# A change to a kernel

A Trainium2 kernel in raw Bass. Each change is traced through the code before it is run; then its result is given, and at the end why.

## The inputs

From the reference program:

~~~python
kernel_name = 'mk_decoder_preln_d1_seqx_r4_41ae4d'
~~~

The reference program's inputs, by name, type and shape:

~~~text
x: float32 [8, 512, 256]
ctx_1024: float32 [8, 64, 256]
mask_SxS2_ik1: int32 [512, 64]
L0_attn_w_q: float32 [16, 64, 256]
L0_attn_w_k: float32 [16, 64, 256]
L0_attn_w_v: float32 [16, 64, 256]
L0_attn_w_o: float32 [1024, 256]
L0_xattn_Wq: float32 [256, 256]
L0_xattn_bq: float32 [256]
L0_xattn_Wk: float32 [256, 256]
L0_xattn_bk: float32 [256]
L0_xattn_Wv: float32 [256, 256]
L0_xattn_bv: float32 [256]
L0_ffn_w1_w: float32 [1024, 256]
L0_ffn_w1_s: float32 [1024]
L0_ffn_w2_w: float32 [1024, 256]
L0_ffn_w2_s: float32 [1024]
L0_ffn_h1_w: float32 [1024, 1024]
L0_ffn_h1_s: float32 [1024]
L0_ffn_h2_w: float32 [1024, 1024]
L0_ffn_h2_s: float32 [1024]
L0_ffn_w3_w: float32 [256, 1024]
L0_ffn_w3_s: float32 [256]
~~~

## The kernel

This version passes the check below. Parts that the changes do not touch are left out, as marked.

~~~python
import concourse.bass as bass
from concourse import mybir
from contextlib import ExitStack
class Chan:
    def __init__(self, sem, step=1):
        self.sem, self.step, self.n = sem, step, 0
class Queues:
    def __init__(self):
        self.q = {k: [] for k in ("tensor", "vector", "scalar", "gpsimd", "sync")}
        self.seen = {k: {} for k in self.q}
    def wait(self, eng, events):
        for ev in events:
            if ev is None:
                continue
            ch, n = ev
            if self.seen[eng].get(ch, 0) < n:
                self.seen[eng][ch] = n
                self.q[eng].append(lambda e, ch=ch, n=n: e.wait_ge(ch.sem, n))
    def put(self, eng, fn, waits=(), sig=None):
        self.wait(eng, waits)
        if sig is None:
            self.q[eng].append(fn)
            return None
        sig.n += sig.step
        self.q[eng].append(lambda e: fn(e).then_inc(sig.sem, sig.step))
        return (sig, sig.n)
class Ring:
    def __init__(self, tiles):
        self.tiles, self.free, self.i = tiles, [[] for _ in tiles], -1
    def ready(self):
        return self.free[(self.i + 1) % len(self.tiles)] is not None
    def take(self):
        self.i += 1
        k = self.i % len(self.tiles)
        f, self.free[k] = self.free[k], None
        assert f is not None
        return k, self.tiles[k], f
B, T, C, H = 8, 512, 256, 16
NT = 4
S2 = 64
NEG = -1e30
DX, DN, DL, LAG = 2, 1, 1, 2
# ... lines 43 to 48 stand in the diff
    put = Q.put
    root = ExitStack()
    x1_d = nc.dram_tensor("x1_scratch", (B, T, C), f32, kind="Internal").ap()
    x2_d = nc.dram_tensor("x2_scratch", (B, T, C), f32, kind="Internal").ap()
    h_d = nc.dram_tensor("h_scratch", (B, 8, 128, T), f32, kind="Internal").ap()
    sems = {}
    def chan(name, step=1):
        if name not in sems:
            sems[name] = Chan(root.enter_context(nc.semaphore(name)), step)
        return sems[name]
    def dma(dst, src, name, waits=()):
        return put("sync", lambda e: e.dma_start(dst, src), waits, chan(name, 16))
    psum = [root.enter_context(nc.psum_tensor(f"bank{i}", [128, 512], f32)) for i in range(8)]
    def sbf(cx, name, shape, dt=f32):
        return cx.enter_context(nc.sbuf_tensor(name, shape, dt))
    ident = sbf(root, "ident", [128, 128])
    identr = sbf(root, "identr", [128, 128], f32r)
    s_c = chan("s_const")
    e0 = put("gpsimd", lambda e: e.memset(ident[:, :], 0.0), (), s_c)
    e_id = put("gpsimd", lambda e: e.affine_select(out=ident[:, :], in_=ident[:, :], compare_op=ALU.not_equal,
               fill=1.0, base=0, pattern=[[-1, 128]], channel_multiplier=1), [e0], s_c)
    e_idr = put("scalar", lambda e: e.activation(identr[:, :], ident[:, :], ACT.Copy), [e_id], chan("s_identr"))
    def copy(eng, dst, src, waits, sig, scale=1.0):
        if eng == "scalar":
            return put(eng, lambda e: e.activation(dst, src, ACT.Copy, scale=scale), waits, sig)
        return put(eng, lambda e: e.tensor_scalar(dst, src, scale, 1.0, ALU.mult, ALU.mult), waits, sig)
# ... lines 75 to 81 stand in the diff
            k, st, free = ring.take()
            e_ld = dma(st[:, 0:m], src[:, a:a + m], f"s_wld{k}", list(free) + list(waits))
            if scale != 1.0:
                e_ld = put("gpsimd", lambda e, st=st, m=m: e.tensor_scalar(
                    st[:, 0:m], st[:, 0:m], scale, 1.0, ALU.mult, ALU.mult), [e_ld], chan("s_wscale"))
            e_hi = copy(eng[0], dst_hi[:, a:a + m], st[:, 0:m], [e_ld] + list(waits), chan("s_whi_" + eng[0]))
            e_lo = minus(eng[1], dst_lo[:, a:a + m], st[:, 0:m], dst_hi[:, a:a + m], [e_hi],
# ... lines 89 to 95 stand in the diff
        return put("tensor", lambda e: e.matmul(dst, wlo, xhi, start=False, stop=last), (), sig)
    def layernorm(tag, x, xn, small, waits, free):
        st = small[:, :, 0:6]
        mv = small[:, :, 6:8]
        rs = small[:, :, 8:9]
        s = chan("s_ln")
        for t in range(NT):
            ev = put("vector", lambda e, t=t: e.bn_stats(st[:, t, :], x[:, t, :]), list(waits) + list(free), s)
        for t in range(NT):
            ev = put("vector", lambda e, t=t: e.bn_aggr(mv[:, t, :], st[:, t, :]), [ev], s)
        ev = put("vector", lambda e: e.tensor_scalar(rs, mv[:, :, 1:2], EPS, None, ALU.add), [ev], s)
        ev = put("gpsimd", lambda e: e.tensor_tensor(rs, rs, half[:, :].rearrange("p (t o) -> p t o", o=1), ALU.pow),
                 [ev, e_half], chan("s_rstd"))
        for t in range(NT):
            ev2 = put("vector", lambda e, t=t: e.tensor_scalar(xn[:, t, :], x[:, t, :], mv[:, t, 0:1], rs[:, t, :],
                      ALU.subtract, ALU.mult), [ev], s)
        return ev2
    def transpose_split(xn, e_xn, XT, free, ring, j, later=None, then=None):
        k, bank, bf = ring.take()
        for t in range(NT):
            ev = put("tensor", lambda e, t=t: e.transpose(bank[:, t * 128:t * 128 + 128],
                     xn[:, t, j * 128:j * 128 + 128], ident[:, :]), [e_xn, e_id] + list(bf),
                     chan("s_xnT") if t == NT - 1 else None)
        e_hi = copy("scalar", XT[:, 0, j, :], bank[:, :], [ev] + list(free), chan("s_xhi"))
        def rest():
            e_lo = minus("vector", XT[:, 1, j, :], bank[:, :], XT[:, 0, j, :], [e_hi] + list(free), chan("s_xlo"))
            ring.free[k] = [e_lo]
            if then:
                then(e_lo)
            return e_lo
        return later(1, rest) if later else rest()
    half = sbf(root, "half", [128, NT])
    e_half = put("gpsimd", lambda e: e.memset(half[:, :], -0.5), (), s_c)
    cx = ExitStack()
    cmask = sbf(cx, "cmask", [128, 128])
    cmaskr = sbf(cx, "cmaskr", [128, 128], f32r)
    e0 = put("gpsimd", lambda e: e.memset(cmask[:, :], 0.0), (), s_c)
    e0 = put("gpsimd", lambda e: e.affine_select(out=cmask[:, :], in_=cmask[:, :], compare_op=ALU.is_ge, fill=NEG,
             base=0, pattern=[[-1, 128]], channel_multiplier=1), [e0], s_c)
    e_cm = put("scalar", lambda e: e.activation(cmaskr[:, :], cmask[:, :], ACT.Copy), [e0], chan("s_identr"))
# ... lines 136 to 139 left out
    XTb = [sbf(cx, f"XT{i}", [128, 2, 2, 512], f32r) for i in range(2)]
    Kb = Ring([sbf(cx, f"K{i}", [128, 2, 512], f32r) for i in range(2)])
    Qb = Ring([sbf(cx, f"Qz{i}", [128, 2, 2, 512], f32r) for i in range(2)])
    Vb = Ring([sbf(cx, f"V{i}", [128, NT, 4, 256], f32r) for i in range(2)])
    Pb = Ring([sbf(cx, f"P{i}", [128, 1280]) for i in range(2)])
    PTb = Ring([sbf(cx, f"PT{i}", [128, 2, 1280], f32r) for i in range(2)])
    Yb = Ring([sbf(cx, f"Y{i}", [128, 2, 512], f32r) for i in range(4)])
    Yf = Ring([sbf(cx, "Yf0", [128, 512])])
    tmpb = Ring([sbf(cx, "ytmp", [128, 512])])
    xb = [sbf(cx, f"x{i}", [128, NT, 256]) for i in range(2)]
    xn = sbf(cx, "xn", [128, NT, 256])
    small = sbf(cx, "lnsmall", [128, NT, 9])
    stats = [sbf(cx, f"stats{i}", [128, 12]) for i in range(4)]
    stage = Ring([Pb.tiles[0][:, 0:1024], Pb.tiles[1][:, 0:1024], xb[1][:, :, :].rearrange("p t c -> p (t c)")])
    x_in = A["x"].rearrange("b (t p) c -> b p t c", p=128)
    x1_v = x1_d.rearrange("b (t p) c -> b p t c", p=128)
    x2_v = x2_d.rearrange("b (t p) c -> b p t c", p=128)
    out_v = out.rearrange("b (t p) c -> b p t c", p=128)
    Sr = Ring([psum[i] for i in (0, 1, 2)])
    Tr = Ring([psum[i] for i in (3, 4)])
    Or = Ring([psum[5]])
    Gr = Ring([psum[i] for i in (6, 7)])
    e_x = {0: dma(xb[0][:, :, :], x_in[0], "s_xld0")}
    flat = lambda w, i: w[:, i, :, :].rearrange("p k f -> p (k f)")
    e_wq = split_weight(stage, flat(Wq, 0), flat(Wq, 1), A["wq"], 2048, scale=0.125)
    e_wk = split_weight(stage, flat(Wk, 0), flat(Wk, 1), A["wk"], 2048)
    e_wv = split_weight(stage, flat(Wv, 0), flat(Wv, 1), A["wv"], 2048)
    e_wo = split_weight(stage, flat(Wo, 0), flat(Wo, 1), A["wo"], 2048)
    for i in range(2):
        Pb.free[i] = list(stage.free[i])
    e_x1free = list(stage.free[2])
    for i, q in enumerate(Qb.tiles):
        for a, (lo_p, hi_p) in enumerate(((64, 128), (0, 64))):
# ... lines 173 to 177 left out
    def defer(n, fn):
        due.append((slot[0] + n, fn))
# ... lines 180 to 183 left out
        for _, fn in now:
# ... lines 185 to 190 left out
        for _ in range(n):
# ... lines 192 to 200 left out
    e_XT, XT_free, e_xacc = {}, [[], []], {}
# ... lines 202 to 217 left out
    e_xn, e_st1 = {}, {}
    def proj(P, which):
        b, p = P // 8, P % 8
        def go():
            X = XTb[b % 2]
            until(lambda: len(e_XT.get(b, ())) == 2 and Gr.ready())
            W, ew = (Wq, e_wq) if which == "q" else (Wk, e_wk)
            k, bank, bf = Gr.take()
            fs = slice(p * 128, p * 128 + 128)
            for c in range(2):
                ev = mm3(bank[:, :], W[:, 0, c, fs], W[:, 1, c, fs], X[:, 0, c, :], X[:, 1, c, :],
                         c == 0, c == 1, list(bf) + e_XT[b] + ew, chan("s_qk") if c == 1 else None)
            if which == "k":
                kb, Kt, kf = Kb.take()
                e1 = copy("scalar", Kt[:, 0, :], bank[:, :], [ev] + list(kf), chan("s_qkhi"))
                def rest():
                    e2 = minus("vector", Kt[:, 1, :], bank[:, :], Kt[:, 0, :], [e1], chan("s_qklo"))
                    pairK[P] = (kb, Kt, e2)
                    Gr.free[k] = [e2]
            else:
                qb, Qt, qf = Qb.take()
                for a in range(2):
                    r = slice(64 * a, 64 * a + 64)
                    e1 = copy("scalar", Qt[r, a, 0, :], bank[r, :], [ev, e_qz] + list(qf), chan("s_qkhi"))
                def rest():
                    for a in range(2):
                        r = slice(64 * a, 64 * a + 64)
                        e2 = minus("vector", Qt[r, a, 1, :], bank[r, :], Qt[r, a, 0, :], [e1, e_qz] + list(qf),
                                   chan("s_qklo"))
                    pairQ[P] = (qb, Qt, e2)
                    Gr.free[k] = [e2]
            defer(1, rest)
            if P % 8 == 7 and which == "q":
                XT_free[b % 2] = [ev]
        return ((which, P), go)
    def vproj(Hf, t):
        b, hh = Hf // 2, Hf % 2
        def go():
            until(lambda: len(e_XT.get(b, ())) == 2 and Gr.ready() and Vb.ready() | (t > 0))
            if t == 0:
                halfV[Hf] = [*Vb.take(), None]
            kb, Vt, vf, _ = halfV[Hf]
            X = XTb[b % 2]
            k, bank, bf = Gr.take()
            ts = slice(t * 128, t * 128 + 128)
            fs = slice(hh * 512, hh * 512 + 512)
            for c in range(2):
                ev = mm3(bank[:, :], X[:, 0, c, ts], X[:, 1, c, ts], Wv[:, 0, c, fs], Wv[:, 1, c, fs],
                         c == 0, c == 1, list(bf) + e_XT[b] + e_wv, chan("s_v") if c == 1 else None)
            src = bank[:, :].rearrange("p (q a d) -> p q a d", q=4, a=2)
            v4 = Vt[:, t, :, :].rearrange("p q (s d) -> p q s d", d=64)
            e1 = copy("scalar", v4[:, :, 0:4:3, :], src, [ev] + list(vf), chan("s_vhi"))
            def rest():
                e2 = minus("vector", v4[:, :, 1:3, :], src, v4[:, :, 0:4:3, :], [e1] + list(vf), chan("s_vlo"))
                Gr.free[k] = [e2]
                halfV[Hf][3] = e2
            defer(1, rest)
        return (("v", Hf, t), go)
    Yslot = {}
    def oproj(Qr, tt):
        b = Qr // 4
        def go():
            until(lambda: 2 * Qr + 1 in Yslot and Gr.ready())
            k, bank, bf = Gr.take()
            for t in (2 * tt, 2 * tt + 1):
                o = bank[:, (t % 2) * 256:(t % 2) * 256 + 256]
                ts = slice(t * 128, t * 128 + 128)
                for i in range(2):
                    P = 2 * Qr + i
                    yk, Yt, ey = Yslot[P]
                    ev = mm3(o, Yt[:, 0, ts], Yt[:, 1, ts], Wo[:, 0, P % 8, :], Wo[:, 1, P % 8, :],
                             i == 0, i == 1, list(bf) + [ey] + e_wo, chan("s_o") if i == 1 else None)
            if tt == 1:
                for i in range(2):
                    Yb.free[Yslot[2 * Qr + i][0]] = [ev]
            xt = xb[b % 2][:, 2 * tt:2 * tt + 2, :].rearrange("p t c -> p (t c)")
            e2 = put("vector", lambda e: e.tensor_tensor(xt, xt, bank[:, :], ALU.add), [ev, e_xn[b]]
                     + ([e_xacc[b, tt]] if (b, tt) in e_xacc else []), chan("s_xacc"))
            Gr.free[k] = [e2]
            e_xacc[b, tt] = e2
            if Qr % 4 == 3 and tt == 1:
                e_st1[b] = dma(x1_v[b], xb[b % 2][:, :, :], f"s_x1st{b % 2}", [e2])
        return (("o", Qr, tt), go)
    OFF = {0: 0, 1: 512, 3: 896, 2: 1024}
    POFF = {3: 0, 2: 512, 1: 896, 0: 1152}
    hd = {}
    def scores(g, i):
        P, a = g // 2, g % 2
        if i == 3:
            need(("q", P)), need(("k", P))
            until(lambda: P in pairQ and P in pairK and Pb.ready())
            pk, Pt, pf = Pb.take()
# ... lines 310 to 314 left out
        k, bank, bf = Sr.take()
# ... lines 316 to 319 left out
        ev = put("tensor", lambda e: e.matmul(bank[:, n - 128:n], identr[:, :], cmaskr[:, :], start=False,
                 stop=True), [e_idr, e_cm], chan("s_S"))
# ... lines 322 to 324 left out
        st = stats[g % 4]
        e1 = put("vector", lambda e: e.tensor_reduce(st[:, i:i + 1], bank[:, 0:n], AX.X, ALU.max, negate=True),
                 [ev] + ([hd[g - 4]["norm"][0]] if g >= 4 else []), chan("s_max"))
        _, Pt, pf = d["P"]
        def rest():
            e2 = put("scalar", lambda e: e.activation(Pt[:, POFF[i]:POFF[i] + n], bank[:, 0:n], ACT.Exp,
                     bias=st[:, i:i + 1], scale=1.0, accum_out=st[:, 4 + i:5 + i]), [e1] + list(pf), chan("s_exp"))
# ... lines 332 to 336 left out
    def normalise(g, i0):
        d = hd[g]
        st = stats[g % 4]
# ... lines 340 to 349 left out
    def transposes(g, u):
        d = hd[g]
        pk, Pt, _ = d["P"]
# ... lines 353 to 356 left out
        tk, PTt, tf = d["PT"]
        k, bank, bf = Tr.take()
        base = OFF[GROUPS[u][0]]
        at = 0
# ... lines 361 to 366 left out
        e1 = copy("scalar", PTt[:, 0, base:base + at], bank[:, 0:at], [ev] + list(tf), chan("s_pthi"))
# ... lines 368 to 374 left out
        if u == 2:
            Pb.free[pk] = [ev]
    def av(g):
# ... lines 378 to 380 left out
        vb, Vt, _, evv = halfV[Hf]
        tk, PTt, _ = d["PT"]
        until(lambda: len(d["pt_ev"]) == 4 and Or.ready() and tmpb.ready() and (a or Yf.ready()))
        k, bank, bf = Or.take()
        n = 0
        for j in range(4):
            w = Vt[:, j, P % 4, a * 128:a * 128 + 128]
            for part in range(2):
                n += 1
                sl = slice(OFF[j], OFF[j] + 512 - 128 * j)
                ev = put("tensor", lambda e, j=j, w=w, part=part, sl=sl, n=n: e.matmul(
                    bank[:, 128 * j:512], w, PTt[:, part, sl], start=n == 1, stop=n == 8),
                    list(bf) + [evv, d["pt_ev"][j]], chan("s_av") if n == 8 else None)
        PTb.free[tk] = [ev]
        if g % 8 == 7:
            Vb.free[vb] = [ev]
        main, other = (slice(0, 64), slice(64, 128)) if a == 0 else (slice(64, 128), slice(0, 64))
        xk, tm, xf = tmpb.take()
        e1 = put("scalar", lambda e: e.activation(tm[main, :], bank[other, :], ACT.Copy), [ev] + list(xf),
                 chan("s_ytmp"))
# ... lines 401 to 405 left out
        def rest():
            e2 = put("vector", lambda e: e.tensor_tensor(Yt[main, :], bank[main, :], tm[main, :], ALU.add),
                     [e1] + list(yfree), chan("s_y"))
            Or.free[k] = [e2]
            tmpb.free[xk] = [e2]
            if a == 1:
                defer(1, lambda: split_y(e2))
        def split_y(e2):
            ok, Yo, of = Yb.take()
            e3 = copy("gpsimd", Yo[:, 0, :], Yt[:, :], [e2] + list(of), chan("s_yhi"))
            e4 = minus("gpsimd", Yo[:, 1, :], Yt[:, :], Yo[:, 0, :], [e3], chan("s_ylo"))
# ... lines 417 to 419 left out
    NG = B * H
# ... lines 421 to 424 left out
    for g in range(NG + LAG):
        P, a = g // 2, g % 2
        cur, prev = g < NG, 1 <= g <= NG
        if cur and a == 0:
# ... lines 429 to 431 left out
            if P % 8 == 2 and b + 1 < B:
                bg += ln1(b + 1)
            Hf = P // 4 + 1
            if Hf < 2 * B:
                bg.append(vproj(Hf, P % 4))
# ... lines 437 to 439 left out
                continue
            if item[0] == "S" and cur:
                scores(g, int(item[1]))
            elif item[0] == "T" and prev:
                transposes(g - 1, int(item[1]))
            elif item == "AV" and g >= LAG:
                av(g - LAG)
                if (g - LAG) % 4 == 3:
                    bg += [oproj((g - LAG) // 4, 0), oproj((g - LAG) // 4, 1)]
            tick()
    run_bg(len(bg))
    until(lambda: not due)
    cx.close()
    phase = [(chan(n), chan(n).n) for n in sems if sems[n].n]
    cx = ExitStack()
# ... lines 455 to 483 stand in the diff
    e_xw = []
    for i, n in enumerate(("xwk", "xwv", "xwq")):
# ... lines 486 to 499 stand in the diff
            ev = mm3(bank[:, :], XW[0][:, 0, c, m * 128:m * 128 + 128], XW[0][:, 1, c, m * 128:m * 128 + 128],
# ... lines 501 to 512 stand in the diff
        for c in range(2):
# ... lines 514 to 530 stand in the diff
        d = X[b]
        d["xn"] = xns.take()
# ... lines 533 to 544 stand in the diff
        d["e_q"] = []
        for m in range(2):
            k, bank, bf = G8.take()
# ... lines 548 to 554 stand in the diff
            G8.free[k] = [e1]
            e2 = copy("scalar", qtt[:, 0, m, :], qt[:, m, :], [e1] + d["qT"][2], chan("s_xqhi"))
            e3 = minus("gpsimd", qtt[:, 1, m, :], qt[:, m, :], qtt[:, 0, m, :], [e2] + d["qT"][2], chan("s_xqlo"))
            d["e_q"].append(e3)
        qf.free[d["qf"][0]] = [e3]
        XTs.free[d["XT"][0]] = [ev]
    def xa_s(b):
        d = X[b]
        k, bank, bf = G8.take()
        qtt = d["qT"][1]
        ks = slice(b * 64, b * 64 + 64)
        for t in range(4):
            ts = slice(t * 128, t * 128 + 128)
            for c in range(2):
                ev = mm3(bank[:, t * 64:t * 64 + 64], qtt[:, 0, c, ts], qtt[:, 1, c, ts], kT[:, 0, c, ks],
# ... lines 570 to 589 stand in the diff
        for t in range(4):
            e4 = put("gpsimd", lambda e, t=t: e.tensor_scalar(pt[:, t, o:o + 64], pt[:, t, o:o + 64],
# ... lines 592 to 646 stand in the diff
    s3b = sbf(root, "s3b", [128, 256])
    xs = Ring([sbf(cx, f"xf{i}", [128, NT, 256]) for i in range(2)])
    xns = Ring([sbf(cx, f"xnf{i}", [128, NT, 256]) for i in range(1)])
    XTs = Ring([sbf(cx, f"XTf{i}", [128, 2, 2, 512], f32r) for i in range(2)])
# ... lines 651 to 663 stand in the diff
        d["x"] = xs.take()
        d["e_x"] = dma(d["x"][1][:, :, :], x2_v[b], f"s_xf{d['x'][0]}", d["x"][2] + [e_x2[b]])
    def f_ln(b):
        d = F[b]
        d["xn"] = xns.take()
        d["sm"] = sm2.take()
        d["e_xn"] = layernorm("l3", d["x"][1], d["xn"][1], d["sm"][1], [d["e_x"]], d["xn"][2] + d["sm"][2])
        sm2.free[d["sm"][0]] = [d["e_xn"]]
        xs.free[d["x"][0]] = [d["e_xn"]]
    def f_xt(b):
        d = F[b]
        d["XT"] = XTs.take()
        d["e_XT"] = [transpose_split(d["xn"][1], d["e_xn"], d["XT"][1], d["XT"][2], G8, j) for j in range(2)]
        xns.free[d["xn"][0]] = d["e_XT"]
    e_H = [None] * 8
    H_free = [[] for _ in range(8)]
    def f_w(b, m):
        d = F[b]
        Xt = d["XT"][1]
        ms = slice(m * 128, m * 128 + 128)
# ... lines 684 to 692 stand in the diff
            XTs.free[d["XT"][0]] = [ev2]
        gk, g_, gf = gt.take()
        e1 = put("scalar", lambda e: e.activation(g_[:, :], bk1[:, :], ACT.Silu, scale=s1c[:, 0, m:m + 1]),
                 [ev1] + list(gf), chan("s_silu"))
        G8.free[k1] = [e1]
        hk, h_, hf = ht.take()
        e2 = put("vector", lambda e: e.scalar_tensor_tensor(h_[:, :], bk2[:, :], s1c[:, 1, m:m + 1], g_[:, :],
                 ALU.mult, ALU.mult), [ev2, e1] + list(hf), chan("s_h"))
        G8.free[k2] = [e2]
        gt.free[gk] = [e2]
        e3 = copy("scalar", Hb[:, 0, m, :], h_[:, :], [e2] + H_free[m], chan("s_hhi"))
# ... lines 704 to 721 stand in the diff
        ok, o_, of = go_.take()
        e1 = put("scalar", lambda e: e.activation(o_[:, :], bank[:, :], ACT.Gelu, scale=s1c[:, 2, m:m + 1]),
                 [ev] + list(of), chan("s_gelu"))
        G8.free[k] = [e1]
        e_hst[b, m] = dma(h_d[b, m], o_[:, :], f"s_hst{ok}", [e1])
        go_.free[ok] = [e_hst[b, m]]
        return ev
    f_load(0)
    f_ln(0)
    f_xt(0)
    f_load(1)
    e_hw_last = [None] * 8
# ... lines 734 to 739 stand in the diff
                f_load(b + 2)
        for m in range(8):
# ... lines 742 to 791 stand in the diff
            e1 = put("vector", lambda e, t=t: e.tensor_tensor(o_[:, t * 256:t * 256 + 256],
                     bank[:, t * 256:t * 256 + 256], s3b[:, :], ALU.mult), [ev, e_s3] + list(of), chan("s_fs"))
        G8.free[k] = [e1]
        xk, xt, _, ex = xg[b]
        xv = xt[:, 2 * tt:2 * tt + 2, :].rearrange("p t c -> p (t c)")
        e2 = put("vector", lambda e: e.tensor_tensor(o_[:, :], o_[:, :], xv, ALU.add), [e1, ex], chan("s_fs"))
        e3 = dma(out_v[b][:, 2 * tt:2 * tt + 2, :].rearrange("p t c -> p t c"),
                 o_[:, :].rearrange("p (t c) -> p t c", t=2), f"s_final{ok}", [e2])
# ... lines 800 to 814 stand in the diff
        g_out(b, 0)
        g_out(b, 1)
    cx.close()
    Q.wait("sync", [(c, c.n) for n, c in sems.items() if n[:-1] in ("s_final", "s_x1st", "s_x2st", "s_hst")])
    with nc.Block() as block:
        @block.sync
        def _(e):
            for f in Q.q["sync"]:
                f(e)
        @block.gpsimd
        def _(e):
            for f in Q.q["gpsimd"]:
                f(e)
        @block.scalar
        def _(e):
            for f in Q.q["scalar"]:
                f(e)
        @block.vector
        def _(e):
            for f in Q.q["vector"]:
                f(e)
        @block.tensor
        def _(e):
            for f in Q.q["tensor"]:
                f(e)
    root.close()
def kernel(**inputs):
# ... lines 842 to 845 left out
    I = {k: np.asarray(v) for k, v in inputs.items()}
# ... lines 847 to 853 left out
    a = {
# ... lines 855 to 864 left out
        "ctxT": I["ctx_1024"].reshape(512, 256).T.reshape(2, 128, 512).transpose(1, 0, 2),
        "mask": I["mask_SxS2_ik1"].reshape(4, 128, 64).transpose(1, 0, 2).reshape(128, 256),
        "w1": kt(I["L0_ffn_w1_w"]),
        "w2": kt(I["L0_ffn_w2_w"]),
        "h1": mkt(I["L0_ffn_h1_w"]),
        "h2": mkt(I["L0_ffn_h2_w"]),
        "w3": kt(I["L0_ffn_w3_w"]),
        "sc": np.stack([col(I[f"L0_ffn_{n}_s"]) for n in ("w1", "w2", "h1", "h2")], 1),
# ... lines 873 to 878 left out
    out = nc.dram_tensor("out_0", (B, T, C), _mybir.dt.float32, kind="ExternalOutput").ap()
# ... lines 880 to 882 left out
~~~

## The check

Each version is built for the chip and then run in the instruction-level simulator with its race detector on. The run must end, and the outputs must be finite and agree with the reference within bounds. A version can fail by a data race, a semaphore race, a deadlock, NaN or inf, wrong values, a read of memory that it has not written, or a refusal by the build. The simulator fills memory that was never written with NaN and refuses most reads of bytes that still belong to an earlier tile. The race detector takes semaphore waits and drains, with what follows from them, as order. Queue order serves between TensorE's matmuls and transposes, except in the row-tile case below; on another engine it does not order a compute instruction's write after an earlier compute instruction's read, whatever the distance. It also counts as data races, when nothing orders them, two engines on one PSUM bank and 32-partition quadrant, reads included; two matmuls from different row tiles of one tiling mode into one bank and quadrant; and two Pool instructions in which different Q7 cores both read or both write the same 16 partitions, the cores being counted from each operand's start partition. A wait on an engine's compute instruction covers its earlier compute instructions. Most reads of SBUF or PSUM bytes last written under another tensor's name are refused, padding included.

## Change 1, to the kernel above

~~~diff
--- before.py
+++ after.py
@@ -43,6 +43,7 @@
 ORDER = ("S3", "T0", "AV", "S2", "T1", "S1", "bg", "T2", "S0", "bg")
 EPS = 1e-5
 def program(nc, A, out):
+    RMAX = bass.bass_isa.ReduceOp.max
     f32, f32r, i32 = mybir.dt.float32, mybir.dt.float32r, mybir.dt.int32
     ACT, ALU, AX = mybir.ActivationFunctionType, mybir.AluOpType, mybir.AxisListType
     Q = Queues()
@@ -75,7 +76,7 @@
     def minus(eng, dst, a, b, waits, sig):
         return put(eng, lambda e: e.tensor_tensor(dst, a, b.bitcast(f32), ALU.subtract), waits, sig)
     stage_n = [0]
-    def split_weight(ring, dst_hi, dst_lo, src, n, scale=1.0, waits=(), eng=("scalar", "vector")):
+    def split_weight(ring, dst_hi, dst_lo, src, n, scale=1.0, waits=(), eng=("scalar", "vector"), rest_max=None):
         evs = []
         for a in range(0, n, 1024):
             m = min(1024, n - a)
@@ -89,7 +90,19 @@
                          chan("s_wlo_" + eng[1]))
             ring.free[k] = [e_lo]
             evs += [e_lo]
+            if rest_max is not None:
+                tile, at, _ = rest_max
+                c, rest_max[1] = at, at + 1
+                rest_max[2] = put("vector", lambda e, c=c, a=a, m=m: e.tensor_reduce(
+                    tile[:, c:c + 1], dst_lo[:, a:a + m].bitcast(f32), AX.X, ALU.max, apply_absolute_value=True),
+                    [e_lo], chan("s_restmax"))
         return evs
+    def rest_flag(rest_max, flag, name):
+        tile, n, ev = rest_max
+        e1 = put("vector", lambda e: e.tensor_reduce(flag[:, 0:1], tile[:, 0:n], AX.X, ALU.max), [ev],
+                 chan("s_restmax"))
+        return put("gpsimd", lambda e: e.partition_all_reduce(flag[:, 1:2], flag[:, 0:1], 128, RMAX), [e1],
+                   chan(name))
     def mm3(dst, whi, wlo, xhi, xlo, first, last, waits, sig):
         put("tensor", lambda e: e.matmul(dst, whi, xhi, start=first, stop=False), waits)
         put("tensor", lambda e: e.matmul(dst, whi, xlo, start=False, stop=False))
@@ -455,29 +468,30 @@
     w1 = sbf(root, "w1", [128, 2, 2, 1024], f32r)
     w2 = sbf(root, "w2", [128, 2, 2, 1024], f32r)
     s1c = sbf(root, "s1c", [128, 4, 8])
+    hw = sbf(root, "hw", [128, 2, 8, 1024], f32r)
+    rmax = [sbf(root, f"rmax{i}", [128, 16]) for i in range(2)]
+    flag = [sbf(root, f"flag{i}", [128, 2]) for i in range(2)]
     XW = [sbf(cx, f"XW{i}", [128, 2, 2, 256], f32r) for i in range(3)]
-    ctf = sbf(cx, "ctf", [128, 2, 512])
     ctr = sbf(cx, "ctr", [128, 2, 2, 512], f32r)
-    kf = sbf(cx, "kf", [128, 2, 512])
     kT = sbf(cx, "kT", [128, 2, 2, 512], f32r)
-    vf_ = sbf(cx, "vf", [128, 4, 256])
     vT = sbf(cx, "vT", [128, 4, 2, 256], f32r)
     bqk = sbf(cx, "bqk", [128, 2, 2])
     bvb = sbf(cx, "bvb", [128, 256])
     mi = sbf(cx, "mi", [128, 256], i32)
     m01 = sbf(cx, "m01", [128, 256])
     mneg = sbf(cx, "mneg", [128, 256])
-    xs = Ring([sbf(cx, f"xs{i}", [128, NT, 256]) for i in range(3)])
+    xs = Ring([sbf(cx, f"xs{i}", [128, NT, 256]) for i in range(2)])
+    xr = Ring([sbf(cx, f"xr{i}", [128, NT, 256]) for i in range(2)])
     xns = Ring([sbf(cx, f"xns{i}", [128, NT, 256]) for i in range(2)])
-    XTs = Ring([sbf(cx, f"XTs{i}", [128, 2, 2, 512], f32r) for i in range(2)])
-    qf = Ring([sbf(cx, f"qf{i}", [128, 2, 512]) for i in range(1)])
-    qT = Ring([sbf(cx, f"qT{i}", [128, 2, 2, 512], f32r) for i in range(2)])
+    XTs = Ring([sbf(cx, "XTs0", [128, 2, 2, 512], f32r)])
+    qf = Ring([sbf(cx, "qf0", [128, 2, 512])])
+    qT = Ring([sbf(cx, "qT0", [128, 2, 2, 512], f32r)])
     sf = Ring([sbf(cx, f"sf{i}", [128, 4, 64]) for i in range(2)])
     pf2 = [sbf(cx, f"pf{i}", [128, 4, 128]) for i in range(2)]
     pT = Ring([sbf(cx, f"pT{i}", [128, 2, 512], f32r) for i in range(2)])
     sm2 = Ring([sbf(cx, f"sm{i}", [128, NT, 9]) for i in range(2)])
     st2 = Ring([sbf(cx, f"st{i}", [128, 12]) for i in range(2)])
-    stage = Ring([sbf(cx, f"stg{i}", [128, 1024]) for i in range(3)])
+    stage = Ring([sbf(cx, f"stg{i}", [128, 1024]) for i in range(2)])
     for e in Q.q:
         Q.wait(e, phase)
     G8 = Ring(psum)
@@ -486,14 +500,20 @@
         e_xw.append(split_weight(stage, flat(XW[i], 0), flat(XW[i], 1), A[n], 512))
     e_small = [dma(bqk[:, :, :], A["bqk"], "s_bqk"), dma(bvb[:, :], A["bv"].broadcast_to([128, 256]), "s_bvb"),
                dma(mi[:, :], A["mask"], "s_mask"), dma(s1c[:, :, :], A["sc"], "s_sc")]
-    ect = dma(ctf[:, :, :], A["ctxT"], "s_ctx")
-    e1 = copy("scalar", ctr[:, 0, :, :], ctf[:, :, :], [ect], chan("s_cthi"))
-    e_ct = minus("vector", ctr[:, 1, :, :], ctf[:, :, :], ctr[:, 0, :, :], [e1], chan("s_ctlo"))
+    def scratch(n):
+        k, t, free = stage.take()
+        return k, t[:, :].rearrange("p (a n) -> p a n", a=n), free
+    ck, ctf, cf = scratch(2)
+    ect = dma(ctf, A["ctxT"], "s_ctx", cf)
+    e1 = copy("scalar", ctr[:, 0, :, :], ctf, [ect], chan("s_cthi"))
+    e_ct = minus("vector", ctr[:, 1, :, :], ctf, ctr[:, 0, :, :], [e1], chan("s_ctlo"))
+    stage.free[ck] = [e_ct]
     e1 = put("vector", lambda e: e.tensor_scalar(m01[:, :], mi[:, :], 0.0, None, ALU.not_equal), [e_small[2]],
              chan("s_m"))
     e_m = put("vector", lambda e: e.tensor_scalar(mneg[:, :], m01[:, :], 1.0, 1e9, ALU.subtract, ALU.mult), [e1],
               chan("s_m"))
     ek = []
+    ck, kf, cf = scratch(2)
     for m in range(2):
         k, bank, bf = G8.take()
         for c in range(2):
@@ -501,12 +521,14 @@
                      ctr[:, 0, c, :], ctr[:, 1, c, :], c == 0, c == 1, e_xw[0] + [e_ct],
                      chan("s_xk") if c else None)
         e1 = put("vector", lambda e, m=m, bank=bank: e.tensor_scalar(kf[:, m, :], bank[:, :], bqk[:, 1, m:m + 1], None,
-                 ALU.add), [ev, e_small[0]], chan("s_xkf"))
+                 ALU.add), [ev, e_small[0]] + list(cf), chan("s_xkf"))
         G8.free[k] = [e1]
         e2 = copy("scalar", kT[:, 0, m, :], kf[:, m, :], [e1], chan("s_xkhi"))
         e3 = minus("vector", kT[:, 1, m, :], kf[:, m, :], kT[:, 0, m, :], [e2], chan("s_xklo"))
         ek.append(e3)
+    stage.free[ck] = [e3]
     ev_ = []
+    ck, vf_, cf = scratch(4)
     for w in range(4):
         k, bank, bf = G8.take()
         ws = slice(w * 128, w * 128 + 128)
@@ -514,17 +536,18 @@
             ev = mm3(bank[:, 0:256], ctr[:, 0, c, ws], ctr[:, 1, c, ws], XW[1][:, 0, c, :], XW[1][:, 1, c, :],
                      c == 0, c == 1, e_xw[1] + [e_ct], chan("s_xv") if c else None)
         e1 = put("vector", lambda e, w=w, bank=bank: e.tensor_tensor(vf_[:, w, :], bank[:, 0:256], bvb[:, :], ALU.add),
-                 [ev, e_small[1]], chan("s_xvf"))
+                 [ev, e_small[1]] + list(cf), chan("s_xvf"))
         G8.free[k] = [e1]
         e2 = copy("scalar", vT[:, w, 0, :], vf_[:, w, :], [e1], chan("s_xvhi"))
         ev_.append(minus("vector", vT[:, w, 1, :], vf_[:, w, :], vT[:, w, 0, :], [e2], chan("s_xvlo")))
+    stage.free[ck] = [ev_[-1]]
     for i in range(2):
         e_pz = put("gpsimd", lambda e, i=i: e.memset(pf2[i][:, :, :], 0.0), (), s_c)
     pf_free = [[e_pz], [e_pz]]
-    X = {}
+    X = [{} for _ in range(B)]
     e_x2 = {}
     def xa_load(b):
-        d = X[b] = {}
+        d = X[b]
         d["x"] = xs.take()
         d["e_x"] = dma(d["x"][1][:, :, :], x1_v[b], f"s_xs{d['x'][0]}", d["x"][2])
     def xa_ln(b):
@@ -533,12 +556,14 @@
         d["sm"] = sm2.take()
         d["e_xn"] = layernorm("l2", d["x"][1], d["xn"][1], d["sm"][1], [d["e_x"]], d["xn"][2] + d["sm"][2])
         sm2.free[d["sm"][0]] = [d["e_xn"]]
+        xs.free[d["x"][0]] = [d["e_xn"]]
+    def xa_t(b):
+        d = X[b]
+        d["XT"] = XTs.take()
+        d["e_XT"] = [transpose_split(d["xn"][1], d["e_xn"], d["XT"][1], d["XT"][2], G8, j) for j in range(2)]
+        xns.free[d["xn"][0]] = d["e_XT"]
     def xa_q(b):
         d = X[b]
-        d["XT"] = XTs.take()
-        es = [transpose_split(d["xn"][1], d["e_xn"], d["XT"][1], d["XT"][2], G8, j) for j in range(2)]
-        xns.free[d["xn"][0]] = es
-        d["e_XT"] = es
         d["qf"] = qf.take()
         d["qT"] = qT.take()
         Xt = d["XT"][1]
@@ -548,7 +573,7 @@
             ms = slice(m * 128, m * 128 + 128)
             for c in range(2):
                 ev = mm3(bank[:, :], XW[2][:, 0, c, ms], XW[2][:, 1, c, ms], Xt[:, 0, c, :], Xt[:, 1, c, :],
-                         c == 0, c == 1, list(bf) + es + e_xw[2], chan("s_xq") if c else None)
+                         c == 0, c == 1, list(bf) + d["e_XT"] + e_xw[2], chan("s_xq") if c else None)
             qt, qtt = d["qf"][1], d["qT"][1]
             e1 = put("vector", lambda e, m=m, bank=bank, qt=qt: e.tensor_scalar(
                 qt[:, m, :], bank[:, :], bqk[:, 0, m:m + 1], None, ALU.add), [ev] + d["qf"][2], chan("s_xqf"))
@@ -570,20 +595,27 @@
                          kT[:, 1, c, ks], c == 0, c == 1, list(bf) + d["e_q"] + ek,
                          chan("s_xS") if (t == 3 and c == 1) else None)
         qT.free[d["qT"][0]] = [ev]
-        sk, st_, sfree = sf.take()
+        d["sf"] = sf.take()
+        sk, st_, sfree = d["sf"]
         s4 = st_[:, :, :].rearrange("p t k -> p (t k)")
         e1 = put("vector", lambda e: e.tensor_tensor(s4, bank[:, 0:256], m01[:, :], ALU.mult), [ev, e_m] + list(sfree),
-                 chan("s_xs1"))
+                 chan("s_xmask"))
         G8.free[k] = [e1]
-        e1 = put("vector", lambda e: e.tensor_tensor(s4, s4, mneg[:, :], ALU.add), [e1], chan("s_xs1"))
-        tk, stt, stf = st2.take()
+        e1 = put("vector", lambda e: e.tensor_tensor(s4, s4, mneg[:, :], ALU.add), [e1], chan("s_xmask"))
+        d["st"] = st2.take()
+        stt = d["st"][1]
         e1 = put("vector", lambda e: e.tensor_reduce(stt[:, 0:4], st_[:, :, :], AX.X, ALU.max, negate=True),
-                 [e1] + list(stf), chan("s_xs1"))
+                 [e1] + list(d["st"][2]), chan("s_xmask"))
+        d["e_s"] = e1
+    def xa_e(b):
+        d = X[b]
+        sk, st_, _ = d["sf"]
+        tk, stt, _ = d["st"]
         pt = pf2[b % 2]
         o = 64 * (b % 2)
         for t in range(4):
             e2 = put("scalar", lambda e, t=t: e.activation(pt[:, t, o:o + 64], st_[:, t, :], ACT.Exp,
-                     bias=stt[:, t:t + 1], scale=1.0, accum_out=stt[:, 4 + t:5 + t]), [e1] + pf_free[b % 2],
+                     bias=stt[:, t:t + 1], scale=1.0, accum_out=stt[:, 4 + t:5 + t]), [d["e_s"]] + pf_free[b % 2],
                      chan("s_xe"))
         sf.free[sk] = [e2]
         e3 = put("vector", lambda e: e.reciprocal(stt[:, 8:12], stt[:, 4:8]), [e2], chan("s_xr"))
@@ -592,55 +624,63 @@
                      stt[:, 8 + t:9 + t], 1.0, ALU.mult, ALU.mult), [e3], chan("s_xn"))
         st2.free[tk] = [e4]
         d["e_p"] = e4
-    def xa_o(b):
+    def xa_pt(b):
         d = X[b]
+        d["xr"] = xr.take()
+        d["e_xr"] = dma(d["xr"][1][:, :, :], x1_v[b], f"s_xr{d['xr'][0]}", d["xr"][2])
         pt = pf2[b % 2]
         k, bank, bf = G8.take()
         for t in range(4):
-            ev = put("tensor", lambda e, t=t, bank=bank: e.transpose(bank[:, t * 128:t * 128 + 128], pt[:, t, :],
-                     ident[:, :]),
-                     list(bf) + [d["e_p"]], chan("s_xpT") if t == 3 else None)
+            ev = put("tensor", lambda e, t=t: e.transpose(bank[:, t * 128:t * 128 + 128], pt[:, t, :],
+                     ident[:, :]), list(bf) + [d["e_p"]], chan("s_xpT") if t == 3 else None)
         pf_free[b % 2] = [ev]
-        pk, ptt, pfr = pT.take()
+        d["pT"] = pT.take()
+        pk, ptt, pfr = d["pT"]
         e1 = copy("scalar", ptt[:, 0, :], bank[:, :], [ev] + list(pfr), chan("s_xphi"))
         e2 = minus("vector", ptt[:, 1, :], bank[:, :], ptt[:, 0, :], [e1], chan("s_xplo"))
         G8.free[k] = [e2]
+        d["e_pT"] = e2
+    def xa_o(b):
+        d = X[b]
+        pk, ptt, _ = d["pT"]
         w = b // 2
-        xk, xt, _ = d["x"]
+        xk, xt, _ = d["xr"]
         es = []
         for tt in range(2):
             k, bank, bf = G8.take()
             for t in range(2):
                 ts = slice((2 * tt + t) * 128, (2 * tt + t) * 128 + 128)
                 ev = mm3(bank[:, t * 256:t * 256 + 256], ptt[:, 0, ts], ptt[:, 1, ts], vT[:, w, 0, :], vT[:, w, 1, :],
-                         True, True, list(bf) + [e2, ev_[w]], chan("s_xo") if t else None)
+                         True, True, list(bf) + [d["e_pT"], ev_[w]], chan("s_xo") if t else None)
             xv = xt[:, 2 * tt:2 * tt + 2, :].rearrange("p t c -> p (t c)")
             e3 = put("vector", lambda e, bank=bank, xv=xv: e.tensor_tensor(xv, xv, bank[:, :], ALU.add),
-                     [ev, d["e_xn"]], chan("s_xacc2"))
+                     [ev, d["e_xr"]], chan("s_xacc2"))
             G8.free[k] = [e3]
             es.append(e3)
         pT.free[pk] = [ev]
         e_x2[b] = dma(x2_v[b], xt[:, :, :], f"s_x2st{xk}", es)
-        xs.free[xk] = [e_x2[b]]
-    xa_load(0)
-    xa_load(1)
-    xa_ln(0)
-    xa_q(0)
-    for b in range(B):
-        if b + 2 < B:
-            xa_load(b + 2)
-        if b + 1 < B:
-            xa_ln(b + 1)
-        xa_s(b)
-        if b + 1 < B:
-            xa_q(b + 1)
-        xa_o(b)
-    e_w1 = split_weight(stage, flat(w1, 0), flat(w1, 1), A["w1"], 2048, eng=("gpsimd", "gpsimd"))
-    e_w2 = split_weight(stage, flat(w2, 0), flat(w2, 1), A["w2"], 2048, eng=("gpsimd", "gpsimd"))
+        xr.free[xk] = [e_x2[b]]
+    rm = [rmax[0], 0, None]
+    hwf = lambda i, m: hw[:, i, m, :]
+    e_h1 = []
+    weights = [lambda: e_w1.extend(split_weight(stage, flat(w1, 0), flat(w1, 1), A["w1"], 2048, rest_max=rm)),
+               lambda: e_w2.extend(split_weight(stage, flat(w2, 0), flat(w2, 1), A["w2"], 2048, rest_max=rm))]
+    weights += [lambda m=m: e_h1.append(split_weight(stage, hwf(0, m), hwf(1, m), A["h1"][m], 1024, rest_max=rm))
+                for m in range(8)]
+    e_w1, e_w2 = [], []
+    STAGES = [xa_load, xa_ln, xa_t, xa_q, xa_s, xa_e, xa_pt, xa_o]
+    for s in range(B + len(STAGES) - 1):
+        for k in reversed(range(len(STAGES))):
+            if 0 <= s - k < B:
+                STAGES[k](s - k)
+        if s >= 1 and weights:
+            weights.pop(0)()
+    for w in weights:
+        w()
+    e_f1 = rest_flag(rm, flag[0], "s_flag")
     cx.close()
     phase = [(chan(n), chan(n).n) for n in sems if sems[n].n]
     cx = ExitStack()
-    hw = sbf(root, "hw", [128, 2, 8, 1024], f32r)
     w3 = sbf(root, "w3", [128, 2, 8, 256], f32r)
     Hb = sbf(root, "Hb", [128, 2, 8, 512], f32r)
     stage = Ring([sbf(root, f"stgf{i}", [128, 1024]) for i in range(2)])
@@ -651,13 +691,40 @@
     sm2 = Ring([sbf(cx, f"smf{i}", [128, NT, 9]) for i in range(1)])
     gt = Ring([sbf(cx, f"gt{i}", [128, 512]) for i in range(2)])
     ht = Ring([sbf(cx, f"ht{i}", [128, 512]) for i in range(2)])
+    hl_tiles = [sbf(cx, f"hl{i}", [128, 512]) for i in range(3)]
+    ot = Ring([sbf(cx, f"ot{i}", [128, 512]) for i in range(2)])
     go_ = Ring([sbf(cx, f"go{i}", [128, 512]) for i in range(2)])
     for e in Q.q:
         Q.wait(e, phase)
     e_s3 = dma(s3b[:, :], A["s3"].broadcast_to([128, 256]), "s_s3")
     G8 = Ring(psum)
-    hwf = lambda i, m: hw[:, i, m, :]
-    e_h1 = [split_weight(stage, hwf(0, m), hwf(1, m), A["h1"][m], 1024) for m in range(8)]
+    regs = [None]
+    def load_flag(i, ev):
+        def go(e):
+            if regs[0] is None:
+                regs[0] = e.alloc_register("low_parts")
+            e.reg_load(regs[0], flag[i][0:1, 1:2].bitcast(i32))
+        put("tensor", go, [ev])
+    def product(parts, waits, last_sig, lo_first):
+        n = len(parts)
+        def mm(e, dst, w, x, start, stop):
+            a, b = (w, x) if lo_first else (x, w)
+            return e.matmul(dst, a, b, start=start, stop=stop)
+        for i, (dst, wh, wl, xh, xl, ws) in enumerate(parts):
+            put("tensor", lambda e, dst=dst, wh=wh, xh=xh, i=i: mm(e, dst, wh, xh, i == 0, False),
+                list(waits) + list(ws))
+            if i < n - 1:
+                put("tensor", lambda e, dst=dst, wh=wh, xl=xl: mm(e, dst, wh, xl, False, False))
+        def low(e):
+            with e.If_ne(regs[0], 0):
+                for dst, wh, wl, xh, xl, _ in parts:
+                    mm(e, dst, wl, xh, False, False)
+        put("tensor", low)
+        dst, wh, wl, xh, xl, _ = parts[-1]
+        return put("tensor", lambda e: mm(e, dst, wh, xl, False, True), (), last_sig)
+    load_flag(0, e_f1)
+    rm = [rmax[1], 0, None]
+    e_w3 = split_weight(stage, flat(w3, 0), flat(w3, 1), A["w3"], 2048, rest_max=rm)
     F = {}
     def f_load(b):
         d = F[b] = {}
@@ -684,9 +751,8 @@
         res = []
         for W, ew in ((w1, e_w1), (w2, e_w2)):
             k, bank, bf = G8.take()
-            for c in range(2):
-                ev = mm3(bank[:, :], W[:, 0, c, ms], W[:, 1, c, ms], Xt[:, 0, c, :], Xt[:, 1, c, :], c == 0, c == 1,
-                         list(bf) + d["e_XT"] + ew, chan("s_gu") if c else None)
+            ev = product([(bank[:, :], W[:, 0, c, ms], W[:, 1, c, ms], Xt[:, 0, c, :], Xt[:, 1, c, :], ())
+                          for c in range(2)], list(bf) + d["e_XT"] + ew, chan("s_gu"), True)
             res.append((k, bank, ev))
         (k1, bk1, ev1), (k2, bk2, ev2) = res
         if m == 7:
@@ -704,18 +770,15 @@
         e4 = minus("vector", Hb[:, 1, m, :], h_[:, :], Hb[:, 0, m, :], [e3] + H_free[m], chan("s_hlo"))
         ht.free[hk] = [e4]
         e_H[m] = e4
-    def hidden(m, e_h, name):
+    def hidden(m, e_h, src, e_in):
         k, bank, bf = G8.take()
-        for c in range(8):
-            cs = slice(c * 128, c * 128 + 128)
-            ev = mm3(bank[:, :], hw[:, 0, m, cs], hw[:, 1, m, cs], Hb[:, 0, c, :], Hb[:, 1, c, :], c == 0, c == 7,
-                     list(bf) + [e_H[c]] + e_h[m], chan("s_hid") if c == 7 else None)
-            if m == 7:
-                H_free[c] = [ev]
+        sl = [slice(c * 128, c * 128 + 128) for c in range(8)]
+        ev = product([(bank[:, :], hw[:, 0, m, sl[c]], hw[:, 1, m, sl[c]], src[0][:, c, :], src[1][:, c, :],
+                       [e_in[c]]) for c in range(8)], list(bf) + e_h[m], chan("s_hid"), True)
         return k, bank, ev
     e_hst = {}
     def f_h(b, m):
-        k, bank, ev = hidden(m, e_h1, "h1")
+        k, bank, ev = hidden(m, e_h1, (Hb[:, 0], Hb[:, 1]), e_H)
         if m == 7:
             for c in range(8):
                 H_free[c] = [ev]
@@ -734,6 +797,7 @@
     for b in range(B):
         for m in range(8):
             f_w(b, m)
+        e_gu_last = (chan("s_gu"), chan("s_gu").n)
         if b + 1 < B:
             f_ln(b + 1)
             if b + 2 < B:
@@ -742,50 +806,45 @@
             e_hw_last[m] = f_h(b, m)
             if m == 4 and b + 1 < B:
                 f_xt(b + 1)
-    e_h2 = [split_weight(stage, hwf(0, m), hwf(1, m), A["h2"][m], 1024, waits=[e_hw_last[m]],
-            eng=("gpsimd", "vector")) for m in range(8)]
-    e_w3 = split_weight(stage, flat(w3, 0), flat(w3, 1), A["w3"], 2048, eng=("gpsimd", "vector"))
-    phase = [(chan(n), chan(n).n) for n in ("s_hst0", "s_hst1", "s_gelu", "s_hlo", "s_hid", "s_gu")]
-    cx.close()
-    cx = ExitStack()
     Gb = [w[:, :, :, :].rearrange("p a k f -> p (a k f)").rearrange("p (c n) -> p c n", c=8) for w in (w1, w2)]
-    hl = Ring([sbf(cx, f"hl{i}", [128, 512]) for i in range(4)])
-    xs = Ring([sbf(cx, f"xg{i}", [128, NT, 256]) for i in range(2)])
-    gt = Ring([sbf(cx, f"gg{i}", [128, 512]) for i in range(2)])
-    ot = Ring([sbf(cx, f"ot{i}", [128, 512]) for i in range(2)])
-    for e in Q.q:
-        Q.wait(e, phase)
     e_G = [None] * 8
-    G_free = [[] for _ in range(8)]
+    G_free = [[e_gu_last] for _ in range(8)]
+    hl = Ring([t[:, :] for t in hl_tiles])
     def g_load(b, m):
         k, t, f = hl.take()
-        e0 = dma(t[:, :], h_d[b, m], f"s_hl{k}", list(f) + [e_hst[b, m]])
-        e1 = copy("gpsimd", Hb[:, 0, m, :], t[:, :], [e0] + H_free[m], chan("s_h2hi"))
-        e2 = minus("vector", Hb[:, 1, m, :], t[:, :], Hb[:, 0, m, :], [e1] + H_free[m], chan("s_h2lo"))
+        e0 = dma(t, h_d[b, m], f"s_hl{k}", list(f) + [e_hst[b, m]])
+        e1 = copy("gpsimd", Gb[0][:, m, :], t, [e0] + G_free[m], chan("s_h2hi"))
+        e2 = minus("vector", Gb[1][:, m, :], t, Gb[0][:, m, :], [e1] + G_free[m], chan("s_h2lo"))
         hl.free[k] = [e2]
-        e_H[m] = e2
+        e_G[m] = e2
+    for m in range(8):
+        g_load(0, m)
+    e_h2 = [split_weight(stage, hwf(0, m), hwf(1, m), A["h2"][m], 1024, waits=[e_hw_last[m]],
+            eng=("scalar", "vector"), rest_max=rm) for m in range(8)]
+    load_flag(1, rest_flag(rm, flag[1], "s_flag"))
     def g_h(m):
-        k, bank, ev = hidden(m, e_h2, "h2")
+        k, bank, ev = hidden(m, e_h2, Gb, e_G)
+        if m == 7:
+            for c in range(8):
+                G_free[c] = [ev]
         gk, g_, gf = gt.take()
         e1 = put("scalar", lambda e: e.activation(g_[:, :], bank[:, :], ACT.Gelu, scale=s1c[:, 3, m:m + 1]),
                  [ev] + list(gf), chan("s_gelu2"))
         G8.free[k] = [e1]
-        e2 = copy("gpsimd", Gb[0][:, m, :], g_[:, :], [e1] + G_free[m], chan("s_ghi"))
-        e3 = minus("vector", Gb[1][:, m, :], g_[:, :], Gb[0][:, m, :], [e2] + G_free[m], chan("s_glo"))
+        e2 = copy("gpsimd", Hb[:, 0, m, :], g_[:, :], [e1] + H_free[m], chan("s_ghi"))
+        e3 = minus("vector", Hb[:, 1, m, :], g_[:, :], Hb[:, 0, m, :], [e2] + H_free[m], chan("s_glo"))
         gt.free[gk] = [e3]
-        e_G[m] = e3
+        e_H[m] = e3
     xg = {}
     def g_out(b, tt):
         k, bank, bf = G8.take()
         for t in range(2):
             ts = slice((2 * tt + t) * 128, (2 * tt + t) * 128 + 128)
-            for c in range(8):
-                ev = mm3(bank[:, t * 256:t * 256 + 256], Gb[0][:, c, ts], Gb[1][:, c, ts], w3[:, 0, c, :],
-                         w3[:, 1, c, :], c == 0, c == 7, list(bf) + [e_G[c]] + e_w3,
-                         chan("s_out") if (t == 1 and c == 7) else None)
+            ev = product([(bank[:, t * 256:t * 256 + 256], w3[:, 0, c, :], w3[:, 1, c, :], Hb[:, 0, c, ts],
+                           Hb[:, 1, c, ts], [e_H[c]]) for c in range(8)], list(bf) + e_w3, chan("s_out"), False)
         if tt == 1:
             for c in range(8):
-                G_free[c] = [ev]
+                H_free[c] = [ev]
         ok, o_, of = ot.take()
         es = []
         for t in range(2):
@@ -800,15 +859,11 @@
         ot.free[ok] = [e3]
         if tt == 1:
             xs.free[xk] = [e2]
-    for m in range(8):
-        g_load(0, m)
     for b in range(B):
         k, t, f = xs.take()
-        xg[b] = (k, t, f, dma(t[:, :, :], x2_v[b], f"s_xg{k}", list(f) + [e_x2[b]]))
+        xg[b] = (k, t, f, dma(t[:, :, :], x2_v[b], f"s_xf{k}", list(f) + [e_x2[b]]))
         for m in range(8):
             g_h(m)
-        if b:
-            pass
         if b + 1 < B:
             for m in range(8):
                 g_load(b + 1, m)
~~~

### Trace

1. Hunks in order.
- `RMAX`; `split_weight` gains a vector `tensor_reduce` into `rmax` (`s_restmax`); `rest_flag` adds a Pool `partition_all_reduce` into `flag` (`s_flag`).
- Phase 2 allocation: `hw`, `rmax`, `flag` join `root`; `ctf`, `kf`, `vf_` become views of `stage` (now 2 slots); new ring `xr`; `xs` 2 slots; `XTs`, `qf`, `qT` 1 slot.
- `xa_*` split into eight skewed stages; w1, w2, h1 splits interleaved; `s_xr{k}` DMA channels, `s_xmask`.
- Phase 3: `hl_tiles`, `ot` allocated early; `load_flag`, `product` with `If_ne` on TensorE; w3 split moved up.
- Phase 4: barrier and `cx` reopening removed; `Gb` and `Hb` swap roles; `xs`, `gt`, `s_xf{k}` reused.

2. SBUF, KiB per partition. Phase 2 root: ident pair 1, w1+w2 32, hw 64, small tiles under 0.5. `cx`: XW 12, ctr 8, kT 8, vT 8, four 1 KiB tiles 4, xs 8, xr 8, xns 8, XTs 8, qf 4, qT 8, sf 2, pf 4, pT 8, stage 8, small 0.5: 106.5. Total about 204.
Bytes: root 1024+16+32768+128+65536+128+16 = 99,616; `cx` 106·1024 = 108,544, plus bqk 16, sm 288, st 96 = 108,944. Sum 208,560 against about 208 KiB; about 4,200 bytes spare covers padding of the small tiles.
Phase 3: root 99,616 + w3 16,384 + Hb 32,768 + stgf 8,192 + s3b 1,024 = 157,984. `cx`: xf 8, xnf 4, XTf 16, gt 4, ht 4, hl 6, ot 4, go 4 = 50 KiB = 51,200, smf 144. Sum 209,328; about 3,500 spare. Both fit.

3. Stage ring, phase 2. Takes: xwk slot 0, xwv 1, xwq 0, `ctf` 1, `kf` 0, `vf_` 1, w1 0. `ctf`'s DMA waits `cf` (xwv's `e_lo`); `kf` and `vf_` writers add `list(cf)`. `kf` is freed by m=1's `e3`, a vector instruction that covers m=0's `e3`, which waited on the scalar read. `vf_` likewise by `ev_[-1]`. The views cover 2×512 and 4×256 = 1024, each fully written before reading.

4. Pipeline rings, reversed order per step. `XTs` (1 slot): step s runs `xa_q(s-3)`, which frees it, before `xa_t(s-2)` takes it. `qT`: `xa_s(s-4)` frees before `xa_q(s-3)`. `xs`: load(2) at s=2 takes slot 0, freed by ln(0) at s=1. `xr`: `xa_pt(2)` at s=8 takes slot 0, freed in `xa_o(0)` at s=7 with the store event. `pf2[0]`: `xa_e(2)` at s=7 waits `pf_free[0]` from `xa_pt(0)` at s=6. No assertion trips; every wait names an earlier issued event, so no cycle forms. Channel `s_xr` (step 1) and `s_xr0`, `s_xr1` are distinct keys. Each `s_xr{k}` load waits for the slot's store, so one DMA is in flight per semaphore.

5. G8 banks in phase 2. The kT and vT matmuls pass no `bf`; takes 0..5 are first uses of banks 0..5 after the barrier, and `xa_t(0)` takes 6, 7. Later takes pass `bf`.

6. `rmax[0]` columns: w1 2, w2 2, h1 8 = 12 of 16. Steps s=1..14 pop all ten lambdas by s=10; `e_w1` is bound before the loop. Each reduce waits `e_lo`; `rest_flag` reads `tile[:, 0:12]` after column 11's event, a vector event covering the earlier ones. `rmax[1]`: w3 2 + h2 8 = 10, reading `0:10`. `a`, `m`, `c` are bound as defaults; `tile` is rebound to the same tensor. The all-reduce waits `e1`; `load_flag` waits `s_flag`. Is `partition_all_reduce` legal as called? The Trainium skill's "GPSIMD Engine Reference" gives partition-axis reduction to this engine; operands are in SBUF. Its internal core pattern and any library load are not in the printed lines.

7. Does the reduce's read of `dst_lo` precede the h2 overwrite of `hw`? The h1 reduces lie before the `phase` barrier. The h2 writes wait `e_hw_last[m]`, the `s_hid` event of the last reader of `hw[:, :, m]`.

8. `product`. The first matmul has `start` at `i == 0`; the last, outside the `If`, carries `stop` and the increment. No increment sits inside the branch, so counts are the same either way. The Trainium skill's "TensorE: Matmul & The Clock Gate" states matmuls complete in program order, so the last one's signal covers the low ones. All `ws` waits precede the branch. A zero flag means all low parts are zero; otherwise its bits are nonzero and all three terms are summed. With `lo_first=False`, `mm` gives lhsT `Hb[:, ., c, ts]` [128,128], rhs w3 [128,256], in the operand order of the old `mm3`, whose lhsT was `Gb`. In `g_out`, t=1's `start` clears bits of the bank after t=0's group finished; data remains. Which flag applies: phase 3 uses w1, w2, h1 (flag 0); flag 1 is loaded after all phase 3 products and covers h2, w3.

9. `Gb` over w1/w2. `G_free` starts at `e_gu_last`, the `s_gu` count after `f_w(7, 7)`: 8·8·2 = 128, the final reader of w1, w2. Gb views keep the tensors' names. `g_load(b+1)` waits `G_free`, set by `g_h(7)` of batch b. `g_h` reads after `e_G[c]`, the vector subtraction that waited on the Pool copy.

10. `Hb` in phase 4. `g_h(m)` b=0 writes after `H_free[m]`, the `f_h(7, 7)` event. Later batches wait on `g_out(b, 1)`'s t=1 event. `g_out` waits `e_H[c]`. Order per trip is `g_h`×8, `g_load(b+1)`, `g_out`×2; `e_H` still holds batch b's events.

11. Removed barrier: waits on `s_hst0/1`, `s_gelu`, `s_hlo`, `s_hid`, `s_gu`. `h_d` reads wait `e_hst[b, m]`. `gt` frees: `[e2]` of `f_w`, which read the Silu output; the Gelu write waits `gf`. `xs`: takes 0..7 in phase 3, take 8 is slot 0, freed by `f_ln(6)`; the DMA waits it, and `s_xf0`'s earlier DMA completed before that layernorm. In phase 4 the free is tt=1's `e2`, covering tt=0's. `hl`, `ot` are fresh, behind the phase-3 barrier. Does `g_h`'s vector write to `Hb[:, 1]` follow `f_w`'s? `H_free` comes after `e_H` through TensorE, which closes it.

12. Deadlock at the seam. Vector order: `g_load(0, ·)` subtractions, then h2 splits, reduces, `rest_flag`. Pool: copies, then the all-reduce. TensorE waits `s_flag` ≥ 2, all from earlier issued work. Stage `stgf`: w3 slots 0, 1, then h2 alternates with frees.

13. `e_small[0]` is not waited in `xa_q`'s bias read, but vector already waited it in the kT loop. `s1c` completion lies in `phase`.

14. Weighing. No printed line yields a race, unwritten read, or deadlock, and both space sums fit by over 3 KiB. The riskiest new memory access is the write of `Gb` over w1/w2 without the barrier, closed by `G_free = [[e_gu_last] ...]`. Remaining risk lies in the builder's acceptance of `partition_all_reduce`, `reg_load` and `If_ne` on TensorE, which printed lines cannot settle. A pass is expected, with a build refusal as the main alternative.

Verdict before the run: it passes the check (chance of passing: 57 in 100).

### Result

The version passed the check.

## Why change 1 passed

A near version failed with a semaphore race:

~~~text
SemaphoreRace: DVE (I-9834) waits for semaphore $156 s_xs1 >= 96, which can be met by SP (I-165) (incremented it to 96) and also by DVE (I-9833) (incremented it to 112): on hardware the wait may pass after either.
~~~

From that version to this one:

~~~diff
--- before.py
+++ after.py
@@ -600,11 +600,11 @@
         s4 = st_[:, :, :].rearrange("p t k -> p (t k)")
         e1 = put("vector", lambda e: e.tensor_tensor(s4, bank[:, 0:256], m01[:, :], ALU.mult), [ev, e_m] + list(sfree),
-                 chan("s_xs1"))
+                 chan("s_xmask"))
         G8.free[k] = [e1]
-        e1 = put("vector", lambda e: e.tensor_tensor(s4, s4, mneg[:, :], ALU.add), [e1], chan("s_xs1"))
+        e1 = put("vector", lambda e: e.tensor_tensor(s4, s4, mneg[:, :], ALU.add), [e1], chan("s_xmask"))
         d["st"] = st2.take()
         stt = d["st"][1]
         e1 = put("vector", lambda e: e.tensor_reduce(stt[:, 0:4], st_[:, :, :], AX.X, ALU.max, negate=True),
-                 [e1] + list(d["st"][2]), chan("s_xs1"))
+                 [e1] + list(d["st"][2]), chan("s_xmask"))
         d["e_s"] = e1
     def xa_e(b):
~~~

The easiest place to break was the name-keyed semaphore table. `chan` creates `Chan(..., step)` once per name and returns the same object afterwards. `xa_load` issues `dma(..., f"s_xs{d['x'][0]}", ...)`, so slot 1 of `xs` produces the name `s_xs1`, first created with step 16. In the near version the three vector instructions of `xa_s` also signalled `chan("s_xs1")`, so SP's DMA and DVE both added 16 to one semaphore. The message shows this: DVE (I-9834) waits for `s_xs1 >= 96`, and either SP (I-165) or DVE (I-9833) can meet that wait. The counts match the `xa_s` mask chain: the loads of batches 1 and 3 give 16 and 32, `xa_s(0)` gives 48, 64 and 80, and the second instruction of `xa_s(1)` waits for 96, which the load of batch 5, released by `xa_ln(3)`, can supply first. The message shows the rule: an increment that a wait did not count, and that can meet the wait in place of one that it counted, must be ordered after the wait or after the increments that it counted, and the load's increment is ordered after neither.

`chan("s_xmask")` closes it. `s_xs1` then counts only slot 1's loads, each waiting on `d["x"][2]`.

The passing kernel carried the same collision. There each slot-1 load after the first waited on `xs.free[xk] = [e_x2[b]]`, the store that followed `xa_s`, which likely kept the increments ordered (not run). The change frees the slot at `xs.free[d["x"][0]] = [d["e_xn"]]`, so loads run beside other batches' `xa_s`. On a chip, a wait met by the DMA's increments would likely let a vector instruction read `s4` before the previous write lands (not run).

The trace in hindsight. Steps 3 to 12 decided it by closing ring, barrier and `Gb` ordering. The trace missed the closest risk: step 1 lists `s_xmask` without testing it, step 4 checks name collisions only for `s_xr`, and step 14 ranks the `Gb` write as riskiest.



The space sums recount correctly (208,560 and 209,328 bytes). Step 2's claim that the spare space covers padding was assumed, and step 6 left the all-reduce's internals open. The result settles that the build accepts the space, `partition_all_reduce`, `reg_load` and `If_ne`.

To carry over. When semaphores are looked up by name and a change frees a ring slot earlier or skews pipeline stages, expand every formatted name such as `f"s_xs{...}"` and compare it with the literal names. When a DMA and a compute engine share one semaphore, each increment that a wait does not count, and that can meet the wait in place of one that it counts, must be ordered after that wait or after the increments that it counts.
